# A change to a kernel

A Trainium2 kernel in raw Bass. Each change is traced through the code before it is run; then its result is given, and at the end why.

## The inputs

The reference program's inputs, by name, type and shape:

~~~text
L0_attn_x: float32 [8, 256, 128]
L0_attn_Wz: float32 [128, 128]
L0_attn_bz: float32 [128]
L0_attn_Wza: float32 [128, 128]
L0_attn_bza: float32 [128]
L0_attn_Wy: float32 [128, 128]
L0_attn_by: float32 [128]
L0_attn_Wya: float32 [128, 128]
L0_attn_bya: float32 [128]
L0_attn_norm_w: float32 [128]
L0_attn_lc_re: float32 [128]
L0_attn_lc_im: float32 [128]
L0_ffn_router_w: float32 [8, 128]
L0_ffn_rg: float32 [8, 128, 512]
L0_ffn_ru: float32 [8, 128, 512]
L0_ffn_rd: float32 [8, 512, 128]
L0_ffn_sg: float32 [128, 1024]
L0_ffn_su: float32 [128, 1024]
L0_ffn_sd: float32 [1024, 128]
L1_attn_W_attn: float32 [128, 384]
L1_attn_b_attn: float32 [384]
L1_attn_W_proj: float32 [128, 128]
L1_attn_b_proj: float32 [128]
L1_ffn_w1_w: float32 [512, 128]
L1_ffn_w1_s: float32 [512]
L1_ffn_w2_w: float32 [512, 128]
L1_ffn_w2_s: float32 [512]
L1_ffn_h1_w: float32 [512, 512]
L1_ffn_h1_s: float32 [512]
L1_ffn_h2_w: float32 [512, 512]
L1_ffn_h2_s: float32 [512]
L1_ffn_w3_w: float32 [128, 512]
L1_ffn_w3_s: float32 [128]
L2_attn_w_r: float32 [128, 128]
L2_attn_w_k: float32 [128, 128]
L2_attn_w_v: float32 [128, 128]
L2_attn_w_g: float32 [128, 128]
L2_attn_w_o: float32 [128, 128]
L2_attn_time_maa_k: float32 [128]
L2_attn_time_maa_v: float32 [128]
L2_attn_time_maa_r: float32 [128]
L2_attn_time_maa_g: float32 [128]
L2_attn_time_decay: float32 [16]
L2_attn_time_faaaa: float32 [16]
L2_attn_ln_g: float32 [128]
L2_attn_ln_b: float32 [128]
L2_ffn_wg_red: float32 [16, 128]
L2_ffn_wg: float32 [8, 16]
L2_ffn_w1: float32 [8, 128, 512]
L2_ffn_b1: float32 [8, 512]
L2_ffn_w2: float32 [8, 512, 128]
L2_ffn_b2: float32 [8, 128]
L3_attn_W: float32 [128, 384]
L3_ffn_w_gate: float32 [128, 8]
L3_ffn_w1: float32 [8, 128, 256]
L3_ffn_w3: float32 [8, 128, 256]
L3_ffn_w2: float32 [8, 256, 128]
~~~

## The kernel

This version passes the check below. Parts that the changes do not touch are left out, as marked.

~~~python
import math
from contextlib import ExitStack
import concourse.bass as bass
from concourse import mybir
F32 = mybir.dt.float32
BF16 = mybir.dt.bfloat16
I32 = mybir.dt.int32
U32 = mybir.dt.uint32
ALU = mybir.AluOpType
ACT = mybir.ActivationFunctionType
AX_X = mybir.AxisListType.X
P = 128
B, SEQ = 8, 256
N = B * SEQ
T = 512
NT = N // T
NTOK = N // P
SPT = T // SEQ
E = 8
CAP = int(1.25 * N / E)
H, HD = 16, 8
HID0, SH0 = 512, 1024
# ... lines 23 to 25 left out
EPS_LN = 1e-5
EPS_RMS = 1e-6
EPS_GN = 1e-5 * 64
EPS_GATE = 1e-4
EPS_F32 = 1.1920928955078125e-07
NEG = -1e30
DOWN = 2.0 ** -16
MATS = ["z0", "za0", "y0", "ya0", "q1", "qs1", "k1", "ks1", "v1", "p1",
        "r2", "k2", "v2", "g2", "o2", "q3", "k3", "v3"]
COLS = [("bz", 1), ("bza", 1), ("by", 1), ("bya", 1), ("norm_w", 1), ("lc_re", 1), ("lc_im", 1),
# ... lines 36 to 40 left out
TABS = [("ones_d", P), ("ident", P), ("dec_c", SEQ), ("dec_s", SEQ), ("gro_c", SEQ), ("gro_s", SEQ),
# ... lines 42 to 45 left out
def offsets(items):
    at, out = 0, {}
    for name, n in items:
        out[name] = (at, n)
        at += n
    return out, at
COL_AT, COL_N = offsets(COLS)
TAB_AT, TAB_N = offsets(TABS)
class Steps:
    def __init__(self, sem, names, turns=1, base=0):
        self.sem, self.names, self.base = sem, {n: k + 1 for k, n in enumerate(names)}, base
        self.per = len(names)
        self.end = base + turns * self.per
    def at(self, name, turn=0):
        return turn * self.per + (self.base + self.names[name])
    def turn_end(self, turn=0):
        return turn * self.per + (self.base + self.per)
def build(nc, d):
    ctx = ExitStack()
    with ctx:
        def sb(name, shape, dt=F32):
            return ctx.enter_context(nc.sbuf_tensor(name, shape, dt))
        def sem(name):
            return ctx.enter_context(nc.semaphore(name))
# ... lines 70 to 76 left out
        wb = sb("wb", [P, 5632])
        work = sb("work", [P, 19968])
        rt = work[:, 10240:11520].rearrange("p (a b) -> p a b", b=NTOK * E)
        ps = ctx.enter_context(nc.psum_tensor("ps", [P, 8, T], F32))
        def mat(name):
            k = MATS.index(name)
            return mats[:, k * P:(k + 1) * P]
        def col(name, k=0, rows=P):
            return cols[0:rows, COL_AT[name][0] + k:COL_AT[name][0] + k + 1]
        def colv(name, rows=P):
            a, n = COL_AT[name]
            return cols[0:rows, a:a + n]
        def tab(name, rows=P):
            a, n = TAB_AT[name]
            return tabs[0:rows, a:a + n]
        def tabseq(name):
            return tab(name).rearrange("p (o s) -> p o s", o=1).broadcast_to([P, SPT, SEQ])
        def two(ap):
            return ap.rearrange("p (o s) -> p o s", s=SEQ)
        identb, causalb, upto, onesb = [bft[:, k * P:(k + 1) * P] for k in range(4)]
        ident = tab("ident")
        def tile(ap, i):
            return ap[:, bass.ds(i * T, T)]
        def bank(k):
            return ps[:, k, :] if isinstance(k, int) else ps[:, bass.ds(k, 1), :].rearrange("p o t -> p (o t)")
        ld_x, ld_small, ld_w0, ld_w1, ld_w23, stored = [sem(n) for n in
            ("ld_x", "ld_small", "ld_w0", "ld_w1", "ld_w23", "stored")]
        met = {n: sem(f"met_{n}") for n in ("pe", "act", "dve")}
        passed = {n: [0] for n in met}
        def meet(name, eng):
            passed[name][0] += 1
            eng.drain().then_inc(met[name], 1)
            for other in met:
                if other != name:
                    eng.wait_ge(met[other], passed[name][0])
        s = {}
        started = []
        def steps(key, names, turns=1, after=None):
            if after is None:
                s[key] = Steps(sem(key), names, turns, 1)
                started.append(s[key].sem)
            else:
                s[key] = Steps(s[after].sem, names, turns, s[after].end)
            return s[key]
# ... lines 121 to 131 left out
        def ln_pe(L, eng):
            a, b = s[f"ln{L}_pe1"], s[f"ln{L}_pe2"]
            with eng.Fori(0, NT) as i:
                eng.matmul(bank(i), tab("ones_d"), tile(x, i), start=True, stop=True).then_inc(a.sem, 1)
            with eng.Fori(0, NT) as i:
                q = s[f"ln{L}_act1"]
                eng.wait_ge(q.sem, q.at("sq", i))
                eng.matmul(bank(i + 4), tab("ones_d"), tile(ln_sq, i), start=True, stop=True).then_inc(b.sem, 1)
            meet("pe", eng)
        def ln_dve(L, eng):
            a, b = s[f"ln{L}_dve1"], s[f"ln{L}_dve2"]
            with eng.Fori(0, NT) as i:
                q = s[f"ln{L}_pe1"]
                eng.wait_ge(q.sem, q.at("mean", i))
                eng.tensor_tensor(tile(xn, i), tile(x, i), bank(i), ALU.subtract).then_inc(a.sem, 1)
            with eng.Fori(0, NT) as i:
                q = s[f"ln{L}_act3"]
                eng.wait_ge(q.sem, q.at("rstd", i))
                eng.tensor_tensor(tile(xn, i), tile(xn, i), tile(ln_rs, i), ALU.mult).then_inc(b.sem, 1)
            meet("dve", eng)
# ... lines 152 to 168 left out
        EPSV = [EPS_LN, EPS_RMS, EPS_GN, EPS_F32]
        def eps_ap(v):
            k = EPSV.index(v)
            return epst[:, k:k + 1]
# ... lines 173 to 286 left out
        R = {k: rt[:, n, :].rearrange("p (t e) -> p t e", e=E) for n, k in enumerate(
# ... lines 288 to 291 left out
        Q = {k: rk[:, n, :] for n, k in enumerate(
# ... lines 293 to 300 left out
        XT = {0: 16384, 2: 16640, 3: 16384}
        xtok = {L: work[:, a:a + N] for L, a in XT.items()}
        xsq = work[:, 0:N]
        NTILES = {2: 24, 3: 39}
        assert NTILES[2] >= (N + E * (P - 1)) // P and NTILES[3] >= (2 * N + E * (P - 1)) // P
        SLOTS = {0: E * CAP, 2: (NTILES[2] + 3) * P, 3: (NTILES[3] + 3) * P}
        xg = {L: nc.dram_tensor(f"xg{L}", (SLOTS[L], P), F32, kind="Internal").ap() for L in SLOTS}
        yg = {L: nc.dram_tensor(f"yg{L}", (SLOTS[L] + P if L == 0 else NTILES[L] * P, P), F32, kind="Internal").ap()
# ... lines 309 to 312 left out
        CH = {0: 2, 2: 1, 3: 2}
        GOT = {0: work[:, 14336:18432], 2: wa[:, 0:2048], 3: wa[:, 0:4096]}
        zeros = work[:, 19456:19968]
        ZEROS = {L: -(-SLOTS[L] // T) + (L == 0) for L in SLOTS}
        zeros_made = sem("zeros_made")
        def chunk0(table, c):
            return table[c * T:(c + 1) * T, :].rearrange("(a p) d -> p a d", p=P)
        def chunk0_sb(ap, c):
            return ap[:, c * T:(c + 1) * T].rearrange("p (a d) -> p a d", d=P)
        def bce(ap):
            return ap.rearrange("p (t o) -> p t o", o=1).broadcast_to([P, NTOK, E])
# ... lines 324 to 328 left out
        DVE_R = {
# ... lines 330 to 335 left out
        PE_R = {0: [f"t{g}" for g in range(6)] + ["cnt"], 2: ["nrm", "wc"] + [f"t{g}" for g in range(6)] + ["cnt"],
                3: [f"t{g}" for g in range(6)] + ["cnt"]}
        ACT_R = {0: [f"q{g}" for g in range(NTOK)] + ["log", "rms", "e2"], 2: ["sqw", "root", "e2"], 3: ["e2"]}
# ... lines 339 to 342 left out
        TW = P + E
        wc = sb("wc", [P, E])
        def group(g):
            return range(3 * g, min(3 * g + 3, NTOK))
# ... lines 347 to 387 left out
        def r_dve(L, eng):
            st, pe, ac = s[f"r{L}_dve"], s[f"r{L}_pe"], s[f"r{L}_act"]
            n = [0]
            def did(ins, name):
                ins.then_inc(st.sem, 1)
                n[0] += 1
                assert st.names[name] == n[0], (L, name, n[0])
                eng.wait_ge(st.sem, st.at(name))
# ... lines 396 to 415 left out
            def best(lg, names, m, oh):
                did(eng.tensor_reduce(Q[m], lg, AX_X, ALU.max), names[0])
                did(eng.tensor_tensor(R["eq"], lg, bce(Q[m]), ALU.is_equal), names[1])
                did(eng.tensor_tensor(R["eq"], R["eq"], code, ALU.mult), names[2])
                did(eng.tensor_reduce(Q["cm"], R["eq"], AX_X, ALU.max), names[3])
                did(eng.tensor_tensor(R[oh], R["eq"], bce(Q["cm"]), ALU.is_equal), names[4])
            best(R["lg"], best1, "m1", "oh1")
            if L == 2:
                did(eng.tensor_copy(selb[:, :], flat["oh1"]), "sel")
                did(eng.tensor_tensor(R["eq"], R["lg"], bce(Q["m1"]), ALU.subtract), "lgm")
            else:
                did(eng.scalar_tensor_tensor(out=R["lg2"], in0=R["oh1"], scalar=NEG, in1=R["lg"],
                                             op0=ALU.mult, op1=ALU.add), "lg2")
                best(R["lg2"], best2[1:], "m2", "oh2")
                did(eng.tensor_tensor(selb[:, :], flat["oh1"], flat["oh2"], ALU.add), "sel")
                did(eng.tensor_tensor(Q["d"], Q["m2"], Q["m1"], ALU.subtract), "d")
            eng.wait_ge(pe.sem, pe.at("cnt"))
            e_t = lambda ap: ap.rearrange("p (e t) -> p e t", t=NTOK)
            did(eng.tensor_copy(e_t(flat["tt"]), ps[:, 6, P:2 * P].rearrange("p (t e) -> p e t", e=E)), "tt")
            did(eng.tensor_tensor_scan(inc[:, 0, :], tab("keep_t"), flat["tt"], 0.0, ALU.mult, ALU.add), "inc")
            did(eng.tensor_tensor(inc[:, 1, :], inc[:, 0, :], flat["tt"], ALU.subtract), "exc")
            did(eng.tensor_tensor(R["cum"], ps[:, 6, 0:P].rearrange("p (t e) -> p t e", e=E),
                                  inc[:, 1, :].rearrange("p (e t) -> p t e", t=NTOK), ALU.add), "cum")
            def of_choice(k, what, name, out):
                oh = R[f"oh{k}"]
                did(eng.tensor_tensor(R["t2"], oh, R[what], ALU.mult), name[0])
                did(eng.tensor_reduce(out, R["t2"], AX_X, ALU.add), name[1])
# ... lines 443 to 453 left out
            else:
# ... lines 455 to 461 left out
                did(eng.tensor_tensor_scan(c["end"], one8[:, :], c["nt"], 0.0,
                                           ALU.mult, ALU.add), "end")
                did(eng.tensor_tensor(c["st"], c["end"], c["nt"], ALU.subtract), "st")
                did(eng.tensor_scalar(c["base"], c["st"], float(P), -1.0, ALU.mult, ALU.add), "base")
                ctmp = xn1[0:1, 0:42 * E].rearrange("p (t e) -> p t e", e=E)
# ... lines 467 to 496 left out
        def scatter(L, eng):
            dv = s[f"r{L}_dve"]
            eng.wait_ge(dv.sem, dv.end)
            eng.wait_ge(zeroed[L], 16 * ZEROS[L])
            for k in range(CH[L]):
                for t in range(NTOK):
                    eng.indirect_dma_start(xg[L], bass.IndirectOffsetOnAxis(ap=slots[:, k, t:t + 1], axis=0),
                                           xtok[L][:, t * P:(t + 1) * P], None, bounds_check=SLOTS[L] - 1,
                                           oob_is_err=False).then_inc(scattered[L], 16)
        def gather(L, eng):
            rows = yg[L].shape[0]
            if L == 0:
                eng.wait_ge(yg0_stored, 16 * NCH0)
            else:
                for k in range(3):
                    eng.wait_ge(s[f"x{L}_stored{k}"].sem, 16 * TURNS[L] + 1)
            for k in range(CH[L]):
                for t in range(NTOK):
                    eng.indirect_dma_start(GOT[L][:, k * N + t * P:k * N + (t + 1) * P], None, yg[L],
                                           bass.IndirectOffsetOnAxis(ap=slots[:, k, t:t + 1], axis=0),
                                           bounds_check=rows - 1, oob_is_err=False).then_inc(gathered[L], 16)
        for L in (0, 2, 3):
# ... lines 519 to 521 left out
        def b_act(L, eng):
            st = s[f"b{L}_act"]
            eng.wait_ge(gathered[L], 16 * NTOK * CH[L])
            for t in range(NTOK):
                g = GOT[L][:, t * P:(t + 1) * P]
                eng.activation(g, g, ACT.Copy, scale=Q["w1"][:, t:t + 1]).then_inc(st.sem, 1)
            meet("act", eng)
        def b_dve(L, eng):
# ... lines 530 to 542 left out
        def b_pe(L, eng):
            st, ac, dv = s[f"b{L}_pe"], s[f"b{L}_act"], s[f"b{L}_dve"]
            for t in range(NTOK):
                if CH[L] == 2:
                    eng.wait_ge(dv.sem, dv.at(f"m{t}"))
                else:
                    eng.wait_ge(ac.sem, ac.at(f"a{t}"))
                mm = eng.transpose(ps[:, t // 4, (t % 4) * P:(t % 4 + 1) * P], GOT[L][:, t * P:(t + 1) * P], ident)
                if t % 4 == 3:
                    mm.then_inc(st.sem, 1)
            meet("pe", eng)
        SW0 = 3 * E * HID0
        NS = SH0 // P
# ... lines 556 to 582 left out
        def sf0_act(eng):
            st, pe, dv = s["sf0_act"], s["sf0_pe"], s["sf0_dve"]
            eng.preload_act_table(ACT.Silu)
            with eng.Fori(0, NT) as i:
                for k in range(NS):
                    eng.wait_ge(pe.sem, pe.at(f"g{k}", i))
                    if k >= 2:
                        eng.wait_ge(dv.sem, dv.at(f"h{k - 2}", i))
                    eng.activation(sf_sg[k % 2], bank(k % 2), ACT.Silu).then_inc(st.sem, 1)
            meet("act", eng)
        def sf0_dve(eng):
            st, pe, ac = s["sf0_dve"], s["sf0_pe"], s["sf0_act"]
            with eng.Fori(0, NT) as i:
                for k in range(NS):
                    eng.wait_ge(pe.sem, pe.at(f"u{k}", i))
                    eng.wait_ge(ac.sem, ac.at(f"s{k}", i))
                    if k >= 3:
                        eng.wait_ge(pe.sem, pe.at(f"d{k - 3}", i))
                    eng.tensor_tensor(sf_h[k % 3], sf_sg[k % 2], bank(2 + k % 2), ALU.mult).then_inc(st.sem, 1)
                eng.wait_ge(pe.sem, pe.at(f"d{NS - 1}", i))
                eng.tensor_tensor(tile(x, i), tile(x, i), bank(6), ALU.add).then_inc(st.sem, 1)
            meet("dve", eng)
# ... lines 605 to 629 left out
        def ef0_sync(eng):
            ac = s["ef0_act"]
            eng.wait_ge(scattered[0], 16 * NTOK * CH[0])
            for c in range(NCH0):
                eng.dma_start(chunk0_sb(xin0, c), chunk0(xg[0], c)).then_inc(xg0_loaded, 16)
            for c in range(NCH0):
                eng.wait_ge(ac.sem, ac.at(f"out{c}"))
                eng.dma_start(chunk0(yg[0], c), chunk0_sb(xin0, c)).then_inc(yg0_stored, 16)
        def ef0_pe(eng):
            st, ac, dv = s["ef0_pe"], s["ef0_act"], s["ef0_dve"]
            def turn_tiles(c, src, name):
                for n in range(4):
                    a = c * T + n * P
                    mm = eng.transpose(ps[:, 6 + c % 2, n * P:(n + 1) * P], src[:, a:a + P], ident)
                mm.then_inc(st.sem, 1)
            eng.wait_ge(xg0_loaded, 16 * NCH0)
# ... lines 646 to 674 left out
        def ef0_act(eng):
            st, pe, dv = s["ef0_act"], s["ef0_pe"], s["ef0_dve"]
            for c in range(NCH0):
                eng.wait_ge(pe.sem, pe.at(f"in{c}"))
                eng.activation(xgT[:, c * T:(c + 1) * T], bank(6 + c % 2), ACT.Copy).then_inc(st.sem, 1)
            for k in range(NK0 + 3):
                if k < NK0:
# ... lines 682 to 685 left out
                for c in outs0.get(k, []):
                    eng.wait_ge(pe.sem, pe.at(f"out{c}"))
                    eng.activation(xin0[:, c * T:(c + 1) * T], bank(6 + c % 2), ACT.Copy).then_inc(st.sem, 1)
            meet("act", eng)
        def ef0_dve(eng):
# ... lines 691 to 704 left out
        TURNS = {2: NTILES[2] // 3, 3: NTILES[3] // 3}
        EW = {2: 2 * HID2 + P, 3: 3 * HID3}
        EBASE = {2: 0, 3: E * (2 * HID2 + P)}
        NBX = {2: HID2 // P, 3: HID3 // P}
        slot_mem = [work[:, 6144 + k * 1408:6144 + (k + 1) * 1408] for k in range(3)]
        x_w = [m[:, 0:512] for m in slot_mem]
        x_h = [m[:, 512:1024] for m in slot_mem]
        x_T = [m[:, 1024:1152] for m in slot_mem]
        x_sg = [m[:, 1024 + 128:1408] for m in slot_mem]
        x_in = [work[:, 18688 + k * P:18688 + (k + 1) * P] for k in range(3)]
        x_out = [work[:, 19072 + k * P:19072 + (k + 1) * P] for k in range(3)]
        x_b1 = [work[:, 11400 + k * 4:11404 + k * 4] for k in range(3)]
        T_BANK, Y_BANK = [0, 6, 7], [4, 5, 4]
        XO = ["g0", "g1", "y0", "g2", "y1", "y2"]
        for L in (2, 3):
            steps(f"x{L}_pe", XO, TURNS[L])
            steps(f"x{L}_turned", ["t0", "t1", "t2"], TURNS[L] + 1)
            steps(f"x{L}_act", ["a0", "a1", "a2"] if L == 3 else ["a0", "r1", "k1", "a1", "r2", "k2", "a2", "r3", "k3"],
                  TURNS[L])
            steps(f"x{L}_ready", ["r0", "r1", "r2"], TURNS[L] + 1)
            steps(f"x{L}_dve", ["h0", "h1", "y0", "h2", "y1", "y2"] if L == 3
                  else ["y0", "r1", "k1", "y1", "r2", "k2", "y2"], TURNS[L])
            for k in range(3):
                steps(f"x{L}_loaded{k}", ["l"] * 1)
                steps(f"x{L}_stored{k}", ["l"] * 1)
        assert TURNS[2] == B
        parts2 = wb[:, 4352:5120].bitcast(BF16).rearrange("p (m n t) -> p m n t", m=2, n=3)
        left2 = wb[:, 5120:5376]
        pd2 = {nm: nc.dram_tensor(f"parts2_{nm}", (n, P, N), BF16, kind="Internal").ap()
               for nm, n in (("r", 5), ("k", 3))}
        steps("parts2_out", ["l"])
        def part2(eng, n, m, i):
            seq = bass.ds(i * SEQ, SEQ)
            src = work[:, bass.ds(i * SEQ + 2048 * m, SEQ)] if m or n == 0 else left2
            return eng.activation(parts2[:, m, n, :], src, ACT.Copy)
        def parts2_sync(eng, i):
            ac = s["x2_act"]
            eng.wait_ge(ac.sem, ac.at("k3", i))
            for nm, m, lo, hi in (("r", 0, 0, 3), ("r", 0, 3, 5), ("k", 1, 0, 3)):
                eng.dma_start(pd2[nm][lo:hi, :, bass.ds(i * SEQ, SEQ)].rearrange("n c t -> c n t"),
                              parts2[:, m, 0:hi - lo, :]).then_inc(s["parts2_out"].sem, 16)
        def experts_of(eng, j):
            v = eng.value_load(etab[0:1, bass.ds(j, 1) if not isinstance(j, int) else slice(j, j + 1)],
                               min_val=0, max_val=E ** 3 - 1)
            return [v % E, v // E % E, v // (E * E)]
        def weights_at(L, e):
            return e * EW[L] + EBASE[L]
        def x_sync(L, eng):
            pe, tn, dv = s[f"x{L}_pe"], s[f"x{L}_turned"], s[f"x{L}_dve"]
            ld = [s[f"x{L}_loaded{k}"].sem for k in range(3)]
            sd = [s[f"x{L}_stored{k}"].sem for k in range(3)]
            def load(t, k):
                eng.dma_start(x_in[k], xg[L][bass.ds(t * P, P), :]).then_inc(ld[k], 16)
            def store(t, k):
                eng.dma_start(yg[L][bass.ds(t * P, P), :], x_out[k]).then_inc(sd[k], 16)
            eng.wait_ge(scattered[L], 16 * NTOK * CH[L])
            for k in range(3):
                load(k, k)
            for k in range(3):
                eng.wait_ge(tn.sem, tn.at(f"t{k}"))
                load(3 + k, k)
            with eng.Fori(0, TURNS[L] - 1) as i:
# ... lines 767 to 778 left out
        def x_pe(L, eng):
# ... lines 780 to 782 left out
            def turn(k, j):
                eng.wait_ge(ld[k], j * 16 + 17)
                eng.transpose(ps[:, T_BANK[k], 0:P], x_in[k], ident).then_inc(tn.sem, 1)
            def first(k, i):
                eng.wait_ge(rd.sem, rd.at(f"r{k}", i))
                for n in range(4):
                    mm = eng.matmul(ps[:, 1 + k, n * P:(n + 1) * P], x_w[k][:, n * P:(n + 1) * P], x_T[k],
                                    start=True, stop=True)
                mm.then_inc(st.sem, 1)
            def second(k, i, at):
                q, nm = (ac, f"a{k}") if L == 2 else (dv, f"h{k}")
                eng.wait_ge(ld_w23, 16)
                eng.wait_ge(q.sem, q.at(nm, i))
                eng.wait_ge(dv.sem, dv.at("y0", i) if k == 2 else i * dv.per + dv.base)
                for n in range(nb):
                    mm = eng.matmul(ps[:, Y_BANK[k], 0:P], x_h[k][:, n * P:(n + 1) * P],
                                    wa[:, bass.ds(at + 512 + n * P, P)], start=(n == 0), stop=(n == nb - 1))
                mm.then_inc(st.sem, 1)
            for k in range(3):
# ... lines 802 to 814 left out
        def x_act(L, eng):
            st, pe, dv = s[f"x{L}_act"], s[f"x{L}_pe"], s[f"x{L}_dve"]
            eng.preload_act_table(ACT.Gelu if L == 2 else ACT.Silu)
            with eng.Fori(0, TURNS[L]) as i:
                for k in range(3):
# ... lines 820 to 827 left out
                    if L == 2:
                        if k == 0:
                            po = s["parts2_out"]
                            eng.wait_ge(po.sem, i * 48 + 1)
                        else:
                            eng.wait_ge(dv.sem, dv.at(f"k{k}", i))
                        for m in range(2):
                            part2(eng, k, m, i).then_inc(st.sem, 1)
            meet("act", eng)
        def x_dve(L, eng):
            st, pe, ac, tn, rd = [s[f"x{L}_{n}"] for n in ("dve", "pe", "act", "turned", "ready")]
            sd = [s[f"x{L}_stored{k}"].sem for k in range(3)]
            def fetch(k, j, e, last=None):
                eng.wait_ge(tn.sem, tn.at(f"t{k}", j))
                eng.tensor_copy(x_w[k], wa[:, bass.ds(weights_at(L, e), 512)])
                if L == 2:
                    b = COL_AT["b1_2"][0]
                    if last is not None:
                        eng.wait_ge(ac.sem, ac.at(f"a{k}", last))
                    eng.tensor_copy(x_b1[k], cols[:, bass.ds(e * 4 + b, 4)])
                eng.tensor_copy(x_T[k], ps[:, T_BANK[k], 0:P]).then_inc(rd.sem, 1)
            def less_part(n, i):
                eng.wait_ge(ac.sem, ac.at(f"k{n + 1}", i))
                r_, k_ = [work[:, bass.ds(i * SEQ + 2048 * m, SEQ)] for m in range(2)]
                eng.tensor_tensor(left2, r_ if n == 0 else left2, parts2[:, 0, n, :], ALU.subtract)\
                   .then_inc(st.sem, 1)
                eng.tensor_tensor(k_, k_, parts2[:, 1, n, :], ALU.subtract).then_inc(st.sem, 1)
            def hidden(k, i):
                eng.wait_ge(ac.sem, ac.at(f"a{k}", i))
                eng.tensor_tensor(x_h[k][:, 0:2 * P], x_sg[k], ps[:, 1 + k, 2 * P:4 * P], ALU.mult)\
                   .then_inc(st.sem, 1)
            def result(k, i, e):
                eng.wait_ge(sd[k], i * 16 + 1)
                eng.wait_ge(pe.sem, pe.at(f"y{k}", i))
                if L == 2:
                    eng.tensor_tensor(x_out[k], ps[:, Y_BANK[k], 0:P], wa[:, bass.ds(weights_at(L, e) + 2 * HID2, P)], ALU.add)\
                       .then_inc(st.sem, 1)
                else:
                    eng.tensor_copy(x_out[k], ps[:, Y_BANK[k], 0:P]).then_inc(st.sem, 1)
            eng.wait_ge(ld_w23, 16)
            for k, e in enumerate(experts_of(eng, 0)):
                fetch(k, 0, e)
            with eng.Fori(0, TURNS[L]) as i:
                here = experts_of(eng, i) if L == 2 else [None] * 3
                ahead = experts_of(eng, i + 1)
                if L == 3:
                    hidden(0, i)
                    hidden(1, i)
# ... lines 876 to 888 left out
        VP = 16 * 136
        q1, k1, v1 = [work[:, k * N:(k + 1) * N] for k in range(3)]
        y1 = q1
        PR = 9 * HD
# ... lines 893 to 911 left out
        pd1 = {nm: nc.dram_tensor(f"parts1_{nm}", (n, HD, H, N), BF16, kind="Internal").ap()
# ... lines 913 to 938 left out
        def p1_act(eng):
            st, dv = s["p1_act"], s["p1_dve"]
            with eng.Fori(0, NT) as i:
                for n, src in enumerate(("", "r", "s")):
                    for m, t in (("q", q1), ("k", k1)):
                        eng.wait_ge(dv.sem, dv.at(m + src, i))
                        eng.activation(tile(parts1[m][n], i), tile(t, i), ACT.Copy).then_inc(st.sem, 1)
            meet("act", eng)
        def p1_dve(eng):
# ... lines 948 to 960 left out
            with eng.Fori(0, NT) as i:
# ... lines 962 to 964 left out
                for n in (1, 2):
                    for m, t in (("q", q1), ("k", k1)):
                        eng.wait_ge(ac.sem, ac.at(f"{m}{n}", i))
                        eng.tensor_tensor(tile(t, i), tile(t, i), tile(parts1[m][n - 1], i), ALU.subtract)\
                           .then_inc(st.sem, 1)
            sv, pv = s["p1_dve_v"], s["p1_pe_v"]
# ... lines 971 to 974 left out
        def c1_sync(eng):
            ac, pe = s["p1_act"], s["c1_pe"]
            def out(m, n, at, i):
                eng.dma_start(pd1[m][at].rearrange("d h t -> h d t")[:, :, i * T:(i + 1) * T],
                              parts1[m][n][:, i * T:(i + 1) * T]).then_inc(parts_out, 16)
            def pack(b, a):
                for r in range(3):
                    rows = slice(r * 3 * HD, (r + 1) * 3 * HD)
                    eng.dma_start(qpk[a][rows], pd1["q"][r:r + 3, :, :, bass.ds(b * SEQ, SEQ)]
                                  .rearrange("j d h t -> (j d) h t")).then_inc(s[packed1[a]].sem, 16)
                    eng.dma_start(kpk[a][rows], pd1["k"][0:3, :, :, bass.ds(b * SEQ, SEQ)]
                                  .rearrange("j d h t -> (j d) h t")).then_inc(s[packed1[a]].sem, 16)
            for i in range(NT):
# ... lines 988 to 1002 left out
        def dve_names(a):
            out = [f"{a}v0", f"{a}v1"]
            out += [f"{a}mx{n}" for n in range(3)]
            for u in range(4):
                for h in range(4 * u, 4 * u + 4):
                    out += [f"{a}c{h}"]
                    if u < 3 and h % 4 != 1:
                        out += [f"{a}mx{3 * (u + 1) + (0, None, 1, 2)[h % 4]}"]
            return out + [f"{a}den"]
        def pe_names1(a):
            out = [f"{a}S{n}" for n in range(3)]
            for h in range(H):
                if h < 12 and h % 4 != 1:
                    out += [f"{a}S{3 * (h // 4 + 1) + (0, None, 1, 2)[h % 4]}"]
                out += [f"{a}T{h}"]
                if h:
                    out += [f"{a}Y{h - 1}"]
            return out + [f"{a}Y{H - 1}"]
        def act_names1(a):
            out = []
            for u in range(4):
                out += [f"{a}e0_{h}" for h in range(4 * u, 4 * u + 4)] + [f"{a}e1_{h}" for h in range(4 * u, 4 * u + 4)]
            return out + [f"{a}y"]
# ... lines 1026 to 1060 left out
                    def tr(h):
                        u = h // 4
                        eng.wait_ge(ac.sem, ac.at(f"{a}e1_{h}", i))
                        if h >= 2:
                            eng.wait_ge(dv.sem, dv.at(f"{a}c{h - 2}", i))
                        pp0 = p0[u % 2][:, (h % 4) * P:(h % 4 + 1) * P]
                        pp1 = p1[u % 2][:, (h % 4) * SEQ:(h % 4 + 1) * SEQ]
                        bk = ps[:, 4 + h % 2, :]
                        eng.transpose(bk[:, 0:P], pp0, ident)
                        eng.transpose(bk[:, P:2 * P], pp1[:, 0:P], ident)
                        eng.transpose(bk[:, 2 * P:3 * P], pp1[:, P:SEQ], ident).then_inc(st.sem, 1)
                    def pv(h):
                        eng.wait_ge(dv.sem, dv.at(f"{a}c{h}", i))
                        if h == 0 and a == 0:
                            eng.wait_ge(ac.sem, i * ac.per + ac.base)
                        yy = ps[:, 6 + a, 0:SEQ]
                        eng.matmul(yy, vpad[a][0][:, h * P:(h + 1) * P], pT[h % 3][:, 0:SEQ],
                                   start=(h == 0), stop=False, skip_group_check=True)
                        eng.matmul(yy[:, P:SEQ], vpad[a][1][:, h * P:(h + 1) * P], pT[h % 3][:, SEQ:SEQ + P],
                                   start=False, stop=(h == H - 1), skip_group_check=True).then_inc(st.sem, 1)
# ... lines 1081 to 1090 left out
        def c1_act(eng):
            st, pe, dv = s["c1_act"], s["c1_pe"], s["c1_dve"]
            eng.preload_act_table(ACT.Exp)
            with eng.Fori(0, B // 2) as i:
                for a in range(2):
# ... lines 1096 to 1114 left out
                    eng.wait_ge(pe.sem, pe.at(f"{a}Y{H - 1}", i))
                    eng.activation(y1[:, bass.ds((i * 2 + a) * SEQ, SEQ)], ps[:, 6 + a, 0:SEQ], ACT.Copy)\
                       .then_inc(st.sem, 1)
            meet("act", eng)
        def c1_dve(eng):
            st, pe, ac = s["c1_dve"], s["c1_pe"], s["c1_act"]
            eng.wait_ge(v_zeroed, 4)
            with eng.Fori(0, B // 2) as i:
                for a in range(2):
                    b = i * 2 + a
                    for c in range(2):
                        eng.tensor_copy(vpad[a][c].rearrange("p (h c) -> p h c", c=136)[:, :, 0:HD],
                                        v1[:, bass.ds(b * SEQ + c * P, P)].rearrange("p (h c) -> p h c", c=HD))\
                           .then_inc(st.sem, 1)
                    def mx(n):
                        u, w = n // 3, n % 3
                        eng.wait_ge(pe.sem, pe.at(f"{a}S{n}", i))
                        if w == 0:
                            eng.tensor_reduce(nmx[:, 32 * a + 4 * u:32 * a + 4 * u + 4],
                                              ps[:, n % 4, :].rearrange("p (h k) -> p h k", h=4), AX_X, ALU.max,
                                              negate=True).then_inc(st.sem, 1)
                        else:
                            h0 = 32 * a + 16 + 4 * u + 2 * (w - 1)
                            eng.tensor_reduce(nmx[:, h0:h0 + 2], ps[:, n % 4, :].rearrange("p (h k) -> p h k", h=2),
                                              AX_X, ALU.max, negate=True).then_inc(st.sem, 1)
# ... lines 1140 to 1148 left out
                    eng.wait_ge(ac.sem, ac.at(f"{a}e1_{H - 1}", i))
                    eng.tensor_copy(den_all[:, bass.ds(b * 32, 32)], den1[:, 32 * a:32 * a + 32])\
                       .then_inc(st.sem, 1)
            meet("dve", eng)
# ... lines 1153 to 1198 left out
        for nm, n in (("w1", 512), ("w2", 512), ("h1", 2048), ("h2", 2048), ("w3", 512)):
            tern[nm] = wb[:, at:at + n]
            at += n
        sgl = [work[:, 16384 + k * T:16384 + (k + 1) * T] for k in range(2)]
# ... lines 1203 to 1211 left out
        def g1_pe(eng):
            st, dv = s["g1_pe_a"], s["g1_dve_a"]
            eng.wait_ge(ld_w1, 16)
            with eng.Fori(0, NT) as i:
                for j in range(4):
# ... lines 1217 to 1222 left out
                    eng.matmul(bank(2 + j % 2), tern["w2"][:, j * P:(j + 1) * P], tile(xn, i), start=True, stop=True)\
                       .then_inc(st.sem, 1)
            for nm, src, key, akey in (("h1", ha, "g1_pe_b", "g1_act_b"), ("h2", hb, "g1_pe_c", "g1_act_c")):
                st, ac = s[key], s[akey]
                with eng.Fori(0, NT) as i:
# ... lines 1228 to 1232 left out
                    for o in range(4):
                        eng.wait_ge(ac.sem, i * ac.per + (ac.base - ac.per + o + 1))
                        for k in range(4):
                            mm = eng.matmul(bank(4 + o), tern[nm][:, k * 512 + o * P:k * 512 + (o + 1) * P],
                                            tile(src[k], i), start=(k == 0), stop=(k == 3))
                        mm.then_inc(st.sem, 1)
            st, ac, dv = s["g1_pe_d"], s["g1_act_c"], s["g1_dve_d"]
# ... lines 1240 to 1285 left out
        aT = [work[:, 16896 + k * 512:16896 + (k + 1) * 512] for k in range(3)]
        kw = wb[:, 0:1024]
        s0 = wb[:, 1024:2048]
        wkt = wb[:, 2048:2064]
        wbt = wb[:, 2064:2192]
        lam = wb[:, 2192:2192 + 16]
        lamc = wb[:, 2208:2209]
        expo = wb[:, 2216:2232]
        g2 = wb[:, 2304:4352]
        steps("t2_act0", ["lam", "lamc", "wk", "wb"] + [f"d{h}" for h in range(H)])
        steps("t2_dve0", ["lamm", "lamcm", "ex"] + [f"m{h}" for h in range(H)] + [f"u{h}" for h in range(H)]
              )
# ... lines 1298 to 1308 left out
        def t2_act(eng):
            st, dv = s["t2_act0"], s["t2_dve0"]
            eng.activation(lam, colv("td_bc"), ACT.Exp).then_inc(st.sem, 1)
            eng.activation(lamc, col("td_ch"), ACT.Exp).then_inc(st.sem, 1)
            eng.wait_ge(dv.sem, dv.at("ex"))
            eng.activation(wkt, expo, ACT.Exp).then_inc(st.sem, 1)
            eng.activation(wbt, tab("iota_q"), ACT.Exp, scale=lamc).then_inc(st.sem, 1)
            for h in range(H):
                eng.activation(decay[:, h * P:(h + 1) * P], tab("lag"), ACT.Exp, scale=lam[:, h:h + 1])\
                   .then_inc(st.sem, 1)
# ... lines 1319 to 1328 left out
                eng.tensor_tensor(dh, dh, tab("before"), ALU.mult).then_inc(st.sem, 1)
# ... lines 1330 to 1366 left out
        def p2_act(eng):
            eng.preload_act_table(ACT.Silu)
            st, pe = s["p2_act"], s["p2_pe"]
            dv = s["p2_dve"]
            eng.wait_ge(dv.sem, dv.at("xg"))
            with eng.Fori(0, NT) as i:
                eng.wait_ge(pe.sem, pe.at("g", i))
                eng.activation(tile(g2, i), bank(2), ACT.Silu).then_inc(st.sem, 1)
            meet("act", eng)
        def p2_dve(eng):
            st = s["p2_dve"]
            x3 = xn[:, :].rearrange("p (b t) -> p b t", t=SEQ)
            d3 = xxs.rearrange("p (b t) -> p b t", t=SEQ)
            eng.tensor_tensor(d3[:, :, 1:SEQ], x3[:, :, 0:SEQ - 1], x3[:, :, 1:SEQ], ALU.subtract)\
               .then_inc(st.sem, 1)
            eng.tensor_scalar(d3[:, :, 0:1], x3[:, :, 0:1], -1.0, None, ALU.mult).then_inc(st.sem, 1)
# ... lines 1383 to 1407 left out
                                         in0=bank(2 + n).rearrange("p (b c) -> p b c", c=P), scalar=float(HD),
                                         in1=same, op0=ALU.mult, op1=ALU.mult).then_inc(d3s.sem, 1)
            meet("dve", eng)
        steps("c2_dve0", ["z0", "z1"])
        steps("c2_dve", [f"{a}{n}" for a in range(2) for n in
              ["v0"] + [f"a{n}" for n in range(4)] + ["v1"] + [f"a{n}" for n in range(4, 8)]], B // 2, "c2_dve0")
        steps("c2_act", ["0y", "1y"], B // 2)
        steps("c2_pe", [f"{a}{n}" for a in range(2) for n in [f"S{n}" for n in range(3)] + [x_ for n in range(8)
              for x_ in ([f"S{n + 3}"] if n + 3 < 8 else []) + [f"Y{n}"]]], B // 2)
        for a in range(2):
            steps(f"c2_packed{a}", ["l"])
        def c2_sync(eng):
            pe = s["c2_pe"]
            def pack(b, a):
                for r in range(3):
                    rows = slice(r * 3 * HD, (r + 1) * 3 * HD)
                    for m, src in enumerate((pd2["r"][r:r + 3], pd2["k"][0:3])):
                        eng.dma_start(pk2[a][rows, m], src[:, :, bass.ds(b * SEQ, SEQ)]
                                      .rearrange("j (d h) t -> (j d) h t", h=H)).then_inc(s[f"c2_packed{a}"].sem, 16)
            for n in met:
                eng.wait_ge(met[n], PHASES.index("x2") + 2)
            eng.wait_ge(s["parts2_out"].sem, 48 * B + 1)
            pack(0, 0)
            pack(1, 1)
            with eng.Fori(0, B // 2 - 1) as i:
                for a in range(2):
                    eng.wait_ge(pe.sem, pe.at(f"{a}S7", i))
                    pack(i * 2 + 2 + a, a)
        def c2_pe(eng):
            st, dv, ac = s["c2_pe"], s["c2_dve"], s["c2_act"]
            with eng.Fori(0, B // 2) as i:
                def S(a, n):
                    c, u = n // 4, n % 4
                    if n == 0:
                        eng.wait_ge(s[f"c2_packed{a}"].sem, i * 96 + 97)
                    if n >= 4:
                        eng.wait_ge(dv.sem, dv.at(f"{a}a{n - 4}", i))
                    elif a == 1:
                        eng.wait_ge(dv.sem, dv.at(f"0a{n + 4}", i))
                    else:
                        eng.wait_ge(dv.sem, i * dv.per + dv.base)
                    for h in range(4 * u, 4 * u + 4):
                        mm = eng.matmul(ps[:, n % 4, (h % 4) * P:(h % 4 + 1) * P],
# ... lines 1451 to 1453 left out
                def Y(a, n):
                    c, u = n // 4, n % 4
                    if n == 0:
                        eng.wait_ge(ac.sem, i * ac.per + ac.base)
                    eng.wait_ge(dv.sem, dv.at(f"{a}a{n}", i))
                    for h in range(4 * u, 4 * u + 4):
                        mm = eng.matmul(ps[:, 4 + a, c * P:(c + 1) * P], vp2[c][:, h * P:(h + 1) * P],
                                        aT[n % 3][:, (h % 4) * P:(h % 4 + 1) * P],
                                        start=(h == 0), stop=(h == H - 1), skip_group_check=True)
                    mm.then_inc(st.sem, 1)
                for a in range(2):
                    for n in range(3):
                        S(a, n)
                    for n in range(8):
                        if n + 3 < 8:
                            S(a, n + 3)
                        Y(a, n)
            meet("pe", eng)
        def c2_act(eng):
            st, pe = s["c2_act"], s["c2_pe"]
            with eng.Fori(0, B // 2) as i:
                for a in range(2):
                    eng.wait_ge(pe.sem, pe.at(f"{a}Y7", i))
                    eng.activation(y2q[:, bass.ds((i * 2 + a) * SEQ, SEQ)], ps[:, 4 + a, 0:SEQ], ACT.Copy)\
                       .then_inc(st.sem, 1)
            meet("act", eng)
        def c2_dve(eng):
            z, st, pe = s["c2_dve0"], s["c2_dve"], s["c2_pe"]
            for c in range(2):
                eng.memset(vp2[c], 0.0).then_inc(z.sem, 1)
            eng.wait_ge(z.sem, z.end)
            with eng.Fori(0, B // 2) as i:
                for a in range(2):
                    for n in range(8):
                        c, u = n // 4, n % 4
                        if u == 0:
                            if a:
                                eng.wait_ge(pe.sem, pe.at(f"0Y{n + 3}", i))
                            else:
                                eng.wait_ge(pe.sem, i * pe.per + pe.base)
                            eng.tensor_copy(vp2[c][:, 0:H * 129].rearrange("p (h c) -> p h c", c=129)[:, :, 0:P:H],
                                            v2[:, bass.ds((i * 2 + a) * SEQ + c * P, P)]
                                            .rearrange("p (c h) -> p h c", h=H)).then_inc(st.sem, 1)
                        eng.wait_ge(pe.sem, pe.at(f"{a}S{n}", i))
                        if n >= 3:
                            eng.wait_ge(pe.sem, pe.at(f"{a}Y{n - 3}", i))
                        elif a:
                            eng.wait_ge(pe.sem, pe.at(f"0Y{[6, 7, 7][n]}", i))
                        eng.tensor_tensor(aT[n % 3], ps[:, n % 4, :], decay[:, u * 4 * P:(u + 1) * 4 * P], ALU.mult)\
                           .then_inc(st.sem, 1)
            meet("dve", eng)
# ... lines 1505 to 1556 left out
        def o2_dve(eng):
# ... lines 1558 to 1568 left out
            with eng.Fori(0, NT) as i:
                q = s["o2_pe1"]
                eng.wait_ge(q.sem, q.at("mean", i))
                eng.tensor_tensor(tile(gn["c"], i), tile(y2q, i), bank(i), ALU.subtract)\
                   .then_inc(s["o2_dve1"].sem, 1)
            st = s["o2_dve2"]
# ... lines 1575 to 1595 left out
        def p3_pe(eng):
            st, dv = s["p3_pe"], s["p3_dve"]
            with eng.Fori(0, NT) as i:
                eng.wait_ge(dv.sem, i * dv.per + dv.base)
                eng.matmul(bank(0), mat("q3"), tile(xn, i), start=True, stop=True).then_inc(st.sem, 1)
                eng.matmul(bank(1), mat("k3"), tile(xn, i), start=True, stop=True).then_inc(st.sem, 1)
            for t in range(NTOK):
                mm = eng.matmul(ps[:, 4 + t // 4, (t % 4) * P:(t % 4 + 1) * P], xn[:, t * P:(t + 1) * P], mat("v3"),
                                start=True, stop=True)
                if t % 4 == 3:
                    mm.then_inc(s["p3_pe_v"].sem, 1)
            meet("pe", eng)
        def p3_dve(eng):
            st, pe = s["p3_dve"], s["p3_pe"]
            with eng.Fori(0, NT) as i:
                for nm, dst, k in (("q", q3, 0), ("k", k3, 1)):
                    eng.wait_ge(pe.sem, pe.at(nm, i))
                    eng.tensor_copy(tile(dst, i), bank(k)).then_inc(st.sem, 1)
            for i in range(NT):
                q = s["p3_pe_v"]
                eng.wait_ge(q.sem, q.at("v", i))
                eng.tensor_copy(v3[:, i * T:(i + 1) * T], bank(4 + i)).then_inc(s["p3_dve_v"].sem, 1)
            meet("dve", eng)
# ... lines 1619 to 1623 left out
            def prev(e):
                return f"c3{half - 1}_{e}" if half else None
            steps(f"c3{half}_pe", [f"{a}{w}" for a in range(2) for w in ("S", "o")], B // 4, prev("pe"))
# ... lines 1627 to 1630 left out
        def c3_pe(half, eng):
            st, dv, ac = s[f"c3{half}_pe"], s[f"c3{half}_dve"], s[f"c3{half}_act"]
            with eng.Fori(0, B // 4) as i:
                for a in range(2):
# ... lines 1635 to 1637 left out
                    for c in range(2):
                        mm = eng.matmul(ps[:, a, c * SEQ:(c + 1) * SEQ], kst3[a][:, c * P:(c + 1) * P],
                                        q3[:, bass.ds(b * SEQ, SEQ)], start=True, stop=True)
                    mm.then_inc(st.sem, 1)
                    eng.wait_ge(dv.sem, dv.at(f"{a}v1", i))
# ... lines 1643 to 1647 left out
        def c3_act(half, eng):
            st, dv, pe = s[f"c3{half}_act"], s[f"c3{half}_dve"], s[f"c3{half}_pe"]
            eng.preload_act_table(ACT.Exp)
            with eng.Fori(0, B // 4) as i:
                for a in range(2):
                    eng.wait_ge(pe.sem, i * pe.per + pe.base)
                    eng.activation(kst3[a], k3[:, bass.ds((i * 2 + a + half * (B // 2)) * SEQ, SEQ)], ACT.Copy).then_inc(st.sem, 1)
                    eng.wait_ge(dv.sem, dv.at(f"{a}nb", i))
                    for c in range(2):
# ... lines 1657 to 1660 left out
        def c3_dve(half, eng):
            st, pe, ac = s[f"c3{half}_dve"], s[f"c3{half}_pe"], s[f"c3{half}_act"]
            with eng.Fori(0, B // 4) as i:
                for a in range(2):
# ... lines 1665 to 1673 left out
                    for c in range(2):
                        eng.tensor_scalar(vs3[a][:, c * P:(c + 1) * P], v3[:, bass.ds(b * SEQ + c * P, P)],
                                          sm3[a][:, 6 + c:7 + c], None, ALU.mult).then_inc(st.sem, 1)
                    eng.wait_ge(pe.sem, pe.at(f"{a}o", i))
                    xt = x[:, bass.ds(b * SEQ, SEQ)]
                    eng.tensor_tensor(xt, xt, ps[:, 2 + a, 0:SEQ], ALU.add).then_inc(st.sem, 1)
            meet("dve", eng)
        PHASES = ["ln0", "r0", "sf0", "ef0", "a0", "b0", "ln1", "p1", "c1", "o1", "g1", "ln2", "r2", "p2", "x2", "c2", "o2", "b2",
                  "ln3", "r3", "p3", "c3 first half", "x3", "c3 second half", "b3"]
        WA_FREE = PHASES.index("o1") + 2
        ALL = len(PHASES) + 1
        set_up = sem("set_up")
        def clear(L, eng):
            for a in range(0, SLOTS[L], T):
                n = min(T, SLOTS[L] - a)
                eng.dma_start(xg[L][a:a + n, :].rearrange("(a p) d -> p a d", p=P),
                              zeros[:, 0:n].rearrange("p (a d) -> p a d", d=P)).then_inc(zeroed[L], 16)
        block = ctx.enter_context(nc.Block())
        @block.sync
        def _(eng):
# ... lines 1694 to 1701 left out
            eng.dma_start(wa[:, :], d["w0"]).then_inc(ld_w0, 16)
            eng.dma_start(wb[:, :], d["w1"]).then_inc(ld_w1, 16)
            clear(2, eng)
            clear(3, eng)
            ef0_sync(eng)
            c1_sync(eng)
            for n in met:
                eng.wait_ge(met[n], WA_FREE)
            eng.dma_start(wa[:, :], d["w23"]).then_inc(ld_w23, 16)
            x_sync(2, eng)
            c2_sync(eng)
            x_sync(3, eng)
            for n in met:
                eng.wait_ge(met[n], ALL)
            eng.dma_start(d["out"], x[:, :]).then_inc(stored, 16)
            eng.wait_ge(stored, 16)
        @block.gpsimd
        def _(eng):
            eng.memset(zeros[:, :], 0.0).then_inc(zeros_made, 1)
            for q in started:
                eng.sem_inc(q, 1)
            for k, v in enumerate(EPSV):
                eng.memset(epst[:, k:k + 1], v * DOWN)
            eng.memset(ones16[:, :], 1.0)
            eng.memset(one8[:, :], 1.0)
            eng.memset(epst[:, 4:5], 0.5 * math.log(DOWN)).then_inc(set_up, 1)
            scatter(0, eng)
            gather(0, eng)
            for n in met:
                eng.wait_ge(met[n], PHASES.index("b0") + 2)
            for k in range(2):
                for c in range(2):
                    eng.memset(vpad[k][c], 0.0).then_inc(v_zeroed, 1)
            for L in (2, 3):
                scatter(L, eng)
                gather(L, eng)
        @block.tensor
        def _(eng):
            eng.wait_ge(set_up, 1)
            eng.wait_ge(ld_x, 32)
            meet("pe", eng)
            ln_pe(0, eng)
            eng.wait_ge(ld_small, 48)
# ... lines 1745 to 1832 left out
def tables():
# ... lines 1834 to 1853 left out
    for n in ("cosq", "sinq", "cosk", "sink"):
        t[n + "_row"] = np.tile(t[n].T, (P, 1))
    t["hmask"] = (p[:, None] // HD == np.arange(H)[None, :])
    t["code"] = np.tile(E - np.arange(E), (P, 1))
# ... lines 1858 to 1860 left out
    t["iota_q"] = np.tile(p, (P, 1))
# ... lines 1862 to 1864 left out
    t["keep_t"] = np.tile(np.arange(P) % NTOK != 0, (P, 1))
    t["first_slot"] = np.tile(np.arange(E) * CAP - 1, (P, 1))
    t["starts"] = np.tile(P * np.arange(NTOK), (P, 1))
    t["tiles"] = np.tile(np.arange(42), (P, 1))
    t["places"] = np.tile([1, E, E * E], (P, 14))
# ... lines 1870 to 1872 left out
def kernel(**inputs):
# ... lines 1874 to 1890 left out
    def rows(v, n):
        return _np.tile(v[None, :], (P, 1)) if n is None else v.reshape(n, P).T
    def below(v):
        return cat([v, _np.zeros((P - v.shape[0], v.shape[1]), v.dtype)], axis=0)
    c = {"bz": rows(a["L0_attn_bz"], 1), "bza": rows(a["L0_attn_bza"], 1), "by": rows(a["L0_attn_by"], 1),
# ... lines 1896 to 1903 left out
         "td_ch": rows(_np.tile(a["L2_attn_time_decay"], HD), 1), "ln_g": rows(a["L2_attn_ln_g"][by], 1),
# ... lines 1905 to 1909 left out
    def up(w):
        return w.transpose(1, 0, 2).reshape(P, -1)
    def down(w):
        return w.reshape(-1, P, w.shape[-1]).transpose(1, 0, 2).reshape(P, -1)
# ... lines 1914 to 1926 left out
    d = {k: nc.dram_tensor(f"in_{k}", v.shape, _mybir.dt.from_np(v.dtype), kind="ExternalInput").ap()
         for k, v in arrays.items()}
    d["out"] = nc.dram_tensor("out", (P, N), F32, kind="ExternalOutput").ap()
# ... lines 1930 to 1933 left out
~~~

## The check

Each version is built for the chip and then run in the instruction-level simulator with its race detector on. The run must end, and the outputs must be finite and agree with the reference within bounds. A version can fail by a data race, a semaphore race, a deadlock, NaN or inf, wrong values, a read of memory that it has not written, or a refusal by the build. The simulator fills memory that was never written with NaN and refuses most reads of bytes that still belong to an earlier tile.

## Change 1, to the kernel above

~~~diff
--- before.py
+++ after.py
@@ -728,21 +728,23 @@
                 steps(f"x{L}_loaded{k}", ["l"] * 1)
                 steps(f"x{L}_stored{k}", ["l"] * 1)
         assert TURNS[2] == B
-        parts2 = wb[:, 4352:5120].bitcast(BF16).rearrange("p (m n t) -> p m n t", m=2, n=3)
-        left2 = wb[:, 5120:5376]
+        parts2_mem = work[:, 10400:11936].bitcast(BF16)
+        def parts2(m, lo, hi, i):
+            return parts2_mem[:, bass.ds(i % 2 * (6 * SEQ) + (3 * m + lo) * SEQ, (hi - lo) * SEQ)]
+        left2 = work[:, 18432:18688]
         pd2 = {nm: nc.dram_tensor(f"parts2_{nm}", (n, P, N), BF16, kind="Internal").ap()
                for nm, n in (("r", 5), ("k", 3))}
         steps("parts2_out", ["l"])
         def part2(eng, n, m, i):
             seq = bass.ds(i * SEQ, SEQ)
             src = work[:, bass.ds(i * SEQ + 2048 * m, SEQ)] if m or n == 0 else left2
-            return eng.activation(parts2[:, m, n, :], src, ACT.Copy)
+            return eng.activation(parts2(m, n, n + 1, i), src, ACT.Copy)
         def parts2_sync(eng, i):
             ac = s["x2_act"]
             eng.wait_ge(ac.sem, ac.at("k3", i))
             for nm, m, lo, hi in (("r", 0, 0, 3), ("r", 0, 3, 5), ("k", 1, 0, 3)):
                 eng.dma_start(pd2[nm][lo:hi, :, bass.ds(i * SEQ, SEQ)].rearrange("n c t -> c n t"),
-                              parts2[:, m, 0:hi - lo, :]).then_inc(s["parts2_out"].sem, 16)
+                              parts2(m, 0, hi - lo, i).rearrange("p (n t) -> p n t", t=SEQ)).then_inc(s["parts2_out"].sem, 16)
         def experts_of(eng, j):
             v = eng.value_load(etab[0:1, bass.ds(j, 1) if not isinstance(j, int) else slice(j, j + 1)],
                                min_val=0, max_val=E ** 3 - 1)
@@ -849,9 +851,9 @@
             def less_part(n, i):
                 eng.wait_ge(ac.sem, ac.at(f"k{n + 1}", i))
                 r_, k_ = [work[:, bass.ds(i * SEQ + 2048 * m, SEQ)] for m in range(2)]
-                eng.tensor_tensor(left2, r_ if n == 0 else left2, parts2[:, 0, n, :], ALU.subtract)\
+                eng.tensor_tensor(left2, r_ if n == 0 else left2, parts2(0, n, n + 1, i), ALU.subtract)\
                    .then_inc(st.sem, 1)
-                eng.tensor_tensor(k_, k_, parts2[:, 1, n, :], ALU.subtract).then_inc(st.sem, 1)
+                eng.tensor_tensor(k_, k_, parts2(1, n, n + 1, i), ALU.subtract).then_inc(st.sem, 1)
             def hidden(k, i):
                 eng.wait_ge(ac.sem, ac.at(f"a{k}", i))
                 eng.tensor_tensor(x_h[k][:, 0:2 * P], x_sg[k], ps[:, 1 + k, 2 * P:4 * P], ALU.mult)\
@@ -1426,7 +1428,7 @@
                                       .rearrange("j (d h) t -> (j d) h t", h=H)).then_inc(s[f"c2_packed{a}"].sem, 16)
             for n in met:
                 eng.wait_ge(met[n], PHASES.index("x2") + 2)
-            eng.wait_ge(s["parts2_out"].sem, 48 * B + 1)
+            eng.wait_ge(s["parts2_out"].sem, 48 * B + 49)
             pack(0, 0)
             pack(1, 1)
             with eng.Fori(0, B // 2 - 1) as i:
@@ -1479,6 +1481,7 @@
             meet("act", eng)
         def c2_dve(eng):
             z, st, pe = s["c2_dve0"], s["c2_dve"], s["c2_pe"]
+            eng.wait_ge(s["parts2_out"].sem, 48 * B + 49)
             for c in range(2):
                 eng.memset(vp2[c], 0.0).then_inc(z.sem, 1)
             eng.wait_ge(z.sem, z.end)
@@ -1720,6 +1723,7 @@
             eng.memset(zeros[:, :], 0.0).then_inc(zeros_made, 1)
             for q in started:
                 eng.sem_inc(q, 1)
+            eng.sem_inc(s["parts2_out"].sem, 48)
             for k, v in enumerate(EPSV):
                 eng.memset(epst[:, k:k + 1], v * DOWN)
             eng.memset(ones16[:, :], 1.0)
~~~

### Trace

1. The diff, hunk by hunk.
 - `parts2` leaves `wb[:, 4352:5120]` for `work[:, 10400:11936]`, viewed as BF16, and gains a half chosen by `i % 2`. `left2` moves from `wb` to `work[:, 18432:18688]`.
 - `part2` and `parts2_sync` use the new accessor; `less_part` reads through it.
 - `c2_sync` waits on `parts2_out` for `48 * B + 49`. `c2_dve` gains the same wait before its memsets.
 - gpsimd adds 48 to `parts2_out` at setup.

2. Shapes. `work[:, 10400:11936]` is 1536 fp32 columns, or 3072 BF16 elements. One half is `6 * SEQ` = 1536 elements. The largest access is i odd, m=1, elements 2 to 3: 1536 + 5*256 = 2816 to 3072. It ends exactly at the view's end. For the DMA, `parts2(0, 0, 3, i)` is 768 elements, rearranged to 3 by 256, matching the `r` rows 0 to 3; `(3,5)` gives 512 elements, n=2. Both tensors lie inside `work` (19968 columns). The ACT writes and DVE reads target SBUF, which both engines may use. Shapes close.

3. Does `left2` hit a live tensor? `xtok[2]` is `work[:, 16640:18688]`, so `left2` covers its last 256 columns. These are read by `scatter(2)`. DVE writes `left2` in `less_part`, after `ac.at("k1", i)`. DVE's first `fetch` waits on `tn`, PE's `turn` waits on `ld`, and sync's loads wait on `scattered[2]` at 16*NTOK. All scatters have landed first. `x_in` starts at 18688, which is where `left2` ends. That suspicion closes on `eng.wait_ge(scattered[L], 16 * NTOK * CH[L])`.

4. Which neighbours does the new `parts2` memory have? The slots are `work[:, 6144 + k * 1408:...]`, ending at 6144 + 4224 = 10368, below 10400. `rt` is 10240:11520, router scratch that `slot_mem` already overlaps; its last uses are partly left out. The printed line `x_b1 = [work[:, 11400 + k * 4:11404 + k * 4] for k in range(3)]` places the bias columns at 11400:11404, 11404:11408 and 11408:11412. All three lie inside 10400:11936, and no hunk moves them.

5. Which part lands there? Column 11400 is BF16 element (11400-10400)*2 = 2000; column 11412 is 2024. The even half is elements 0 to 1535 (columns 10400:11168) and misses them. In the odd half, m=0 n=1 is 1536+256 = 1792 to 2047, columns 11296:11424, covering all twelve bias columns. So on turns 1, 3, 5 and 7, step `r2` on ACT overwrites every `x_b1`.

6. Is `x_b1` live then? The `L == 2` branch of `fetch` writes `x_b1[k]` for the next turn after `ac.at(f"a{k}", last)`. The Gelu that consumes it is in left-out lines of `x_act`, but the `a{k}` wait guards that reader. The printed ACT order is a0, r1, k1, a1, r2, k2, a2, r3, k3. In turn 1, `r2` precedes a2. The `fetch(2, ...)` for turn 2 waits for a2 of turn 1, so the value for turn 1 was placed earlier. If a2 reads the bias in place, it reads BF16 pairs as fp32.

7. Are the two writers ordered? ACT's `r2` follows a1 and waits on `dv.at("k1", i)`. DVE's `k1` comes from `less_part(0)`. DVE's fetch of `x_b1[1]` for turn 2 waits on a1 of turn 1, which ACT reaches before `r2`. If that fetch stands after `less_part(0)` on DVE, nothing makes it wait for `r2`, nor `r2` for it: two engines write columns 11404:11408 unordered. The exact position is in the left-out lines of `x_dve`. The step list `y0, r1, k1, y1, ...` does not print where each fetch stands.

8. A second pair covers another placement. `fetch(2, ...)` waits for a2 of the turn and writes 11408:11412. Sync's DMA for that turn waits for `k3` and reads `parts2(0, 0, 3, i)`, which on an odd turn includes those columns. If the fetch follows `less_part(1)` and `result(2, ...)`, ACT can reach k3 and the DMA can start with no link to the fetch. If it precedes `less_part(1)`, its bias store is ordered before `k3` and the DMA, but the part is corrupted. A fetch after `result(2, ...)` races.

9. The semaphore. gpsimd raises it to 1, then 49; both increments precede `set_up`. Turn i waits for `i * 48 + 1`. Turn 0 needs 1 and turn 1 needs 49, both already there. Turn 2 needs 97, meant as "turn 0's three DMAs landed". Sync issues turn 1's DMAs after k3 of turn 1 and can do so before ACT's turn-2 wait, and nothing has waited for turn 0's.

10. Can different increments meet 97? Both turns can be in flight, with 96 increments outstanding and 48 needed. The Trainium skill, in its DMA page, states that two DMAs in flight sharing one semaphore can fill each other's count, and that completion is not FIFO per issuing engine. Turn 1's increments may therefore satisfy the wait while turn 0's DMA still reads the even half that ACT is about to write. This is a real semaphore fault, arising at turn 2.

11. The final waits. After eight turns the total is 49 + 8*48 = 433, and `48 * B + 49` = 433, so all DMAs have landed. The `c2_sync` wait and the new `c2_dve` wait are exact, and neither starves. No deadlock appears.

12. Ranking. The `x_b1` overlap is certain in address and begins in turn 1, with unordered accesses by DVE against ACT or the outgoing DMA under such a fetch placement. The ambiguous count begins in turn 2 and could be the first report if the detector weighs it sooner. Wrong values would follow from the bias overwrite if no detector stopped the run. The forecast is a data race over the bias columns, with the semaphore race close behind.

Verdict before the run: it fails with a data race (chance of passing: 4 in 100).

### Result

The version failed with a data race.

~~~text
RaceCondition: Single-core race (core 0)
WRITE(work) without proper synchronization with prior op READ(work) which is Activation instruction #553, but this WRITE is only synchronized with Activation instructions through #552.
Prior Instruction I-4742 : ACT Activation wait:S[x2_pe]>=R[Activation_tmp_4739] out=[dt.float32@work_set+8064:[[19968, 128], [1, 128]]] in=[dt.float32@ps_set+1024:[[4096, 128], [1, 128]], dt.float32@work_set+11404:[[19968, 128], [1, 1]], 1, 0] func=ActivationFunctionType.Gelu 
Current Instruction I-4757 : ACT Activation out=[dt.bfloat16@work_set:R[Activation_tmp_4755][[39936, 128], [1, 256]]] in=[dt.float32@work_set+18432:[[19968, 128], [1, 256]], 0, 1, 0] func=ActivationFunctionType.Copy  update:S[x2_act]++1
~~~

## Trying a fix

Step 5 found the overlap. I-4742 is a Gelu of slot 1 (output 8064) reading bias column 11404; I-4757 copies `left2` (18432) over it. `x_b1` needs memory outside both halves: `x_sg`, likely idle in layer 2. Step 10's mixed count needs sync to order successive turns.

~~~diff
--- before.py
+++ after.py
@@ -714,5 +714,5 @@
         x_in = [work[:, 18688 + k * P:18688 + (k + 1) * P] for k in range(3)]
         x_out = [work[:, 19072 + k * P:19072 + (k + 1) * P] for k in range(3)]
-        x_b1 = [work[:, 11400 + k * 4:11404 + k * 4] for k in range(3)]
+        x_b1 = [m[:, 0:4] for m in x_sg]
         T_BANK, Y_BANK = [0, 6, 7], [4, 5, 4]
         XO = ["g0", "g1", "y0", "g2", "y1", "y2"]
@@ -743,4 +743,5 @@
             ac = s["x2_act"]
             eng.wait_ge(ac.sem, ac.at("k3", i))
+            eng.wait_ge(s["parts2_out"].sem, i * 48 + 49)
             for nm, m, lo, hi in (("r", 0, 0, 3), ("r", 0, 3, 5), ("k", 1, 0, 3)):
                 eng.dma_start(pd2[nm][lo:hi, :, bass.ds(i * SEQ, SEQ)].rearrange("n c t -> c n t"),
~~~

The biases move to columns 7296, 8704 and 10112, outside `parts2`. Before turn i's DMAs sync waits for 48i + 49, exactly setup plus all earlier turns, so ACT's 48i + 1 can no longer be filled by turn i - 1 early; the other half stays writable meanwhile. The last total stays 433. The remaining risk is a left-out layer 2 use of `x_sg`, or a live tensor under 11412:11936 that the first fault hid. Chance of passing: 82 in 100.

The patched version passed the check.

The pass bears out the new bias memory: no left-out layer 2 line was found in conflict over the four columns taken from each `x_sg`; the patched version was not run on a chip. Nothing live under 11412:11936 was reported. The patch cures the overlap. Its added wait cures the mixed count and gives up the overlap of one turn's DMAs with the next turn's, but no run tested that line alone. Both halves stay in use.

## Why change 1 failed

The deciding rule comes from the message: the checker wants a wait or an explicit drain even between two ACT instructions when the later writes what the earlier reads. Before the change the parts lay in `wb`, away from `x_b1`, so none was needed.

A chip would likely be harmed whatever becomes of that pair (not run): after `r2` the same ACT queue reaches `a2`, whose bias was overwritten. This rests on `ahead = experts_of(eng, i + 1)` placing turn 1's bias fetch in turn 0; the fetch call is left out.

The trace in hindsight. Step 5 decided it. Step 12 forecast the data race over the bias columns but named other pairs, "unordered accesses by DVE against ACT or the outgoing DMA", which the printed lines neither prove nor refute. The reported pair is ACT's own Gelu read and ACT's own copy write, which no step named as a race. Steps 6, 7 and 8 rested on left-out lines of `x_act` and `x_dve`; the message settles only that Gelu reads the bias in place, leaving the fetch placement open. The second fault, steps 9 and 10, was not reported. Its count recomputes: 97 - 49 = 48, with 96 possible. The patched version lacks it: sync waits for `i * 48 + 49` before each turn's issue, so a turn's increments are ordered after all that ACT's next wait counts.

To carry over. When a buffer moves into a hand-carved region, compare every half and part with each small slice there, and check readers on the writing engine too. When it becomes double-buffered, also check that DMAs sharing one semaphore cannot fill each other's count.
